# A change to a kernel

A Trainium2 kernel in Tile. Each change is traced through the code before it is run; then its result is given, and at the end why.

## The inputs

From the reference program:

~~~python
kernel_name = 'mk_gnn_ffn_d2_gnn_r8_e9f0b8'
~~~

The reference program's inputs, by name, type and shape:

~~~text
x: float32 [6250, 256]
src: int32 [100000]
dst: int32 [100000]
edge_weight: float32 [100000]
L0_gnn_W1: float32 [256, 256]
L0_gnn_al1: float32 [2, 128]
L0_gnn_ar1: float32 [2, 128]
L0_gnn_b1: float32 [2, 128]
L0_gnn_W2: float32 [256, 256]
L0_gnn_al2: float32 [1, 256]
L0_gnn_ar2: float32 [1, 256]
L0_gnn_b2: float32 [1, 256]
L0_ffn_Wg: float32 [256, 8]
L0_ffn_bg: float32 [8]
L0_ffn_W1: float32 [8, 256, 512]
L0_ffn_b1: float32 [8, 512]
L0_ffn_W2: float32 [8, 512, 256]
L0_ffn_b2: float32 [8, 256]
L1_gnn_W1: float32 [256, 256]
L1_gnn_b1: float32 [256]
L1_gnn_W2: float32 [256, 256]
L1_gnn_b2: float32 [256]
L1_gnn_gamma: float32 [256]
L1_gnn_beta: float32 [256]
L1_ffn_Wr: float32 [256, 8]
L1_ffn_br: float32 [8]
L1_ffn_W1: float32 [8, 256, 512]
L1_ffn_b1: float32 [8, 512]
L1_ffn_W2: float32 [8, 512, 256]
L1_ffn_b2: float32 [8, 256]
L1_ffn_gamma: float32 [256]
L1_ffn_beta: float32 [256]
~~~

## The kernel

This version passes the check below. Parts that the changes do not touch are left out, as marked.

~~~python
import math
from contextlib import ExitStack
import numpy as np
import concourse.bacc as bacc
import concourse.bass as bass
import concourse.bass_utils as bass_utils
import concourse.tile as tile
from concourse import mybir
from concourse._compat import with_exitstack
from concourse.masks import make_identity
F32 = mybir.dt.float32
BF16 = mybir.dt.bfloat16
# ... lines 13 to 15 left out
OP = mybir.AluOpType
# ... lines 17 to 22 left out
P = 128
NP = 125
D = 256
KD = D // P
CH = 17
G = CH * P
TB = 4
TG = 7
TL = 5
# ... lines 32 to 36 left out
def network(ctx: ExitStack, tc: tile.TileContext, a, out, n_nodes: int, n_edges: int):
    nc = tc.nc
    NT = a["x"].shape[0] // NP
    NE, _, F = a["L0_ffn_W1"].shape
    KF = F // P
# ... lines 42 to 46 left out
    const = ctx.enter_context(tc.tile_pool(name="const", bufs=1))
    dram = ctx.enter_context(tc.tile_pool(name="dram", bufs=1, space=DRAM))
    held = ctx.enter_context(tc.tile_pool(name="held", bufs=1))
# ... lines 50 to 67 left out
    pidx = const.tile([P, 1], F32, name="pidx")
# ... lines 69 to 75 left out
    some = held.tile([1, 1], I32, name="some")
# ... lines 77 to 97 left out
        nc.sync.dma_start(t, bass.AP(tensor=ap.tensor, offset=ap.offset, ap=[[0, P], [1, n]]))
        return t
    def edge_ranges():
        CW = -(-n_edges // P)
        with tc.tile_pool(name="rng", bufs=1) as pool, tc.tile_pool(
            name="rng_ps", bufs=2, space=PSUM
        ) as ps:
# ... lines 105 to 125 left out
            after = pool.tile([P, P], F32, name="after")
# ... lines 127 to 161 left out
            nc.vector.scalar_tensor_tensor(
                c(6), bad, float(n_edges), c(6), op0=OP.mult, op1=OP.add
# ... lines 164 to 169 left out
            nc.vector.tensor_scalar(
                more, jg, c(6), None, op0=OP.is_lt, op1=OP.add, accum_out=c(7)
# ... lines 172 to 175 left out
            nc.vector.tensor_scalar(c(14), c(13), -1.0, 1.0, op0=OP.mult, op1=OP.add)
            p = ps.tile([P, 512], F32, name="p")
            nc.tensor.matmul(
                p[:, :NT], c(14).to_broadcast([NT, P]), identf[:NT, :NT], start=True, stop=True
# ... lines 180 to 183 left out
            nc.vector.scalar_tensor_tensor(c(9), c(9), -float(G), c(5), op0=OP.mult, op1=OP.add)
# ... lines 185 to 198 left out
            nc.vector.tensor_scalar(kf, kf, pidx, None, op0=OP.is_le, op1=OP.add, accum_out=tq)
            nc.vector.scalar_tensor_tensor(c0_row, tq, -float(CH), pidx, op0=OP.mult, op1=OP.add)
            nc.vector.tensor_scalar(c0_row, c0_row, 0.0, None, op0=OP.is_equal)
# ... lines 202 to 205 left out
            for g in range(NG):
                nc.vector.tensor_scalar(
                    row_base[:, g : g + 1], tq, float(g * TG * NP), None, op0=OP.add
# ... lines 209 to 213 left out
            for w in range(0, IW, 512):
                step = pool.tile([NT, 512], F32, name="step", bufs=2)
                nc.vector.tensor_scalar(step, it[:, w : w + 512], cum, None, op0=OP.is_ge)
                p = ps.tile([P, 512], F32, name="p")
                nc.tensor.matmul(p[:1, :], ones[:NT, 0:1], step, start=True, stop=True)
# ... lines 219 to 222 left out
                nc.tensor.matmul(p[:1, :], c(11), step, start=True, stop=True)
# ... lines 224 to 236 left out
    def edge_lists():
        R = TG * CH
        with tc.tile_pool(name="lst", bufs=2) as pool, tc.tile_pool(
            name="lst_ps", bufs=2, space=PSUM
        ) as ps:
            for g in range(NG):
# ... lines 243 to 250 left out
                for j, off in enumerate(offs):
                    s = slice(j * CH, (j + 1) * CH)
                    nc.sync.dma_start(
                        raw[s], a["edges"][bass.ds(off, G), :].rearrange("(c p) k -> c p k", p=P)
                    )
                    nc.sync.dma_start(
                        wraw[s], a["edge_weight"][bass.ds(off, G), :].rearrange("(c p) k -> c (p k)", p=P)
                    )
                sf = pool.tile([R, P], F32, name="sf")
                nc.scalar.copy(sf[:rows], raw[:rows, :, 0])
# ... lines 261 to 266 left out
                nc.scalar.copy(db[:rows], df[:rows])
                nc.sync.dma_start(dl_d[t0 * CH : t0 * CH + rows, :], db[:rows])
                pt = ps.tile([P, 4, P], F32, name="pt")
                nc.tensor.matmul(
                    pt[:rows, 3, 0:1], prior[:rows, :rows], df[:rows, P - 1 : P], start=True, stop=True
                )
                for i, v in enumerate((sf, df, wraw)):
                    nc.tensor.transpose(pt[:, i, :rows], v[:rows], identf[:rows, :rows])
# ... lines 275 to 278 left out
                nc.vector.tensor_tensor(new[:rows, 0:1], df[:rows, 0:1], pt[:rows, 3, 0:1], OP.not_equal)
# ... lines 280 to 284 left out
                nc.vector.tensor_copy(src_all[:, s], pt[:, 0, :rows])
                nc.vector.tensor_copy(dl_all[:, s], pt[:, 1, :rows])
                nc.vector.tensor_scalar(w_all[:, s], pt[:, 2, :rows], 0.0, None, op0=OP.max)
# ... lines 288 to 291 left out
    def normalize(pool, outs, ins, keep=None):
        n, p = len(ins), ins[0].shape[0]
        mv = keep if keep is not None else pool.tile([P, TB, 2], F32, name="mv")
        for j, x in enumerate(ins):
            st = pool.tile([P, 6], F32, name="st", bufs=4)
            nc.vector.bn_stats(st[:p], x)
            nc.vector.bn_aggr(mv[:p, j, :], st[:p])
        nc.scalar.activation(mv[:p, :n, 1:2], mv[:p, :n, 1:2], AF.Sqrt, bias=eps[:p])
        nc.vector.reciprocal(mv[:p, :n, 1:2], mv[:p, :n, 1:2])
        for j, (o, x) in enumerate(zip(outs, ins)):
            nc.vector.tensor_scalar(
                o, x, mv[:p, j, 0:1], mv[:p, j, 1:2], op0=OP.subtract, op1=OP.mult
            )
    def transpose_to(xT, ps, ins, func=AF.Copy):
        n, q = len(ins), ins[0].shape[0]
        for k in range(KD):
            pt = ps.tile([P, TB, P], F32, name="pt")
            for j, x in enumerate(ins):
                nc.tensor.transpose(pt[:, j, :q], x[:, k * P : (k + 1) * P], identf[:q, :q])
            nc.scalar.activation(
                xT[:, k, : n * q].rearrange("p (j q) -> p j q", q=q), pt[:, :n, :q], func
# ... lines 313 to 315 left out
    def gat_weights(pool, W, al, ar, H):
# ... lines 317 to 319 left out
        for s, v in enumerate((al, ar)):
            vb = row_to_all(pool, v, f"vb{s}")
            for h in range(H):
                for k in range(KD):
                    pr = pool.tile([P, D], F32, name="pr", bufs=2)
                    nc.vector.tensor_mul(pr[:, :d], wl[:, k, h * d : (h + 1) * d], vb[:, h * d : (h + 1) * d])
                    nc.vector.tensor_reduce(
                        wl[:, k, D + s * H + h : D + s * H + h + 1], pr[:, :d], AX.X, OP.add
                    )
        return wl
    def cur_pools(st):
        return dict(
            rec=st.enter_context(tc.tile_pool(name="e_rec", bufs=1)),
# ... lines 333 to 339 left out
    def gather(pl, table, width, off, base):
        rec = pl["rec"].tile([P, CH, 2], I32, name="rec")
        nc.sync.dma_start(
            rec, a["edges"][bass.ds(off, G), :].rearrange("(p c) k -> p c k", c=CH)
        )
        dl = pl["rec"].tile([P, CH], F32, name="dl")
        nc.vector.tensor_scalar(dl, rec[:, :, 1], base, None, op0=OP.subtract)
        z = pl["z"].tile([P, CH, width], F32, name="z")
        for c in range(CH):
            nc.gpsimd.indirect_dma_start(
                out=z[:, c, :], out_offset=None, in_=table[:, :],
                in_offset=bass.IndirectOffsetOnAxis(ap=rec[:, c, 0:1], axis=0),
            )
        return dl, z
    def sums(pl, dl, weight, z, parts):
        pacc = pl["acc"].tile([P, 512], F32, name="pacc")
        for h, (lo, hi) in enumerate(parts):
            wt = pl["m"].tile([P, CH, P], F32, name="wt", bufs=1)
            for c in range(CH):
                nc.vector.tensor_scalar(
                    wt[:, c, :], iota, dl[:, c : c + 1], weight[:, c, h : h + 1],
                    op0=OP.is_equal, op1=OP.mult,
                )
            for c in range(CH):
                nc.tensor.matmul(
                    pacc[:, lo:hi], wt[:, c, :], z[:, c, lo:hi], start=(c == 0), stop=(c == CH - 1)
                )
        return pacc
    def attend(pl, table, H, off, base, er_t, m_old):
        d = D // H
        w = gat_width(H)
        dl, z = gather(pl, table, w + H, off, base)
        nb = pl["m"].tile([P, CH, P], BF16, name="nb")
        for c in range(CH):
            nc.vector.tensor_scalar(
                nb[:, c, :], iota_b, dl[:, c : c + 1], -BIG, op0=OP.not_equal, op1=OP.mult
            )
        own = pl["m"].tile([P, CH, P], F32, name="own")
        groups = [(c, min(4, CH - c)) for c in range(0, CH, 4)]
        mxp = pl["rec"].tile([P, H, len(groups)], F32, name="mxp")
        for g, (c0, n) in enumerate(groups):
# ... lines 381 to 383 left out
            nc.scalar.activation(
                own[:, c0 : c0 + n, :], po[:, :n, :], AF.Identity, bias=1.0, scale=1.0 / BIG
            )
        for h in range(H):
            for g, (c0, n) in enumerate(groups):
                pm = pl["mx"].tile([P, 4, P], F32, name="pm")
                for j in range(n):
                    c = c0 + j
                    nc.tensor.matmul(pm[:, j, :], nb[:, c, :], identb, start=True, stop=False)
                    nc.tensor.matmul(
                        pm[:, j, :], z[:, c, w + h : w + h + 1].to_broadcast([P, P]), identf,
# ... lines 395 to 399 left out
        nc.vector.tensor_reduce(sm[:, 0:H], mxp, AX.X, OP.max)
# ... lines 401 to 407 left out
        for c in range(CH):
            nc.tensor.matmul(pe[:, c, :], own[:, c, :], em, start=True, stop=True)
        ex = pl["rec"].tile([P, CH, H], F32, name="ex")
        nc.vector.tensor_add(ex, z[:, :, w : w + H], pe[:, :, 0:H])
        nc.vector.scalar_tensor_tensor(ex, ex, SLOPE, ex, op0=OP.mult, op1=OP.max)
        nc.vector.tensor_sub(ex, ex, pe[:, :, H:])
        nc.vector.tensor_scalar(ex, ex, 0.0, None, op0=OP.min)
        nc.scalar.activation(ex, ex, AF.Exp)
        pacc = sums(pl, dl, ex, z, [(h * (d + 1), (h + 1) * (d + 1)) for h in range(H)])
        return pacc, em[:, H:]
    def general(acc, block):
# ... lines 419 to 421 left out
        with tc.For_i(0, any_, 1):
            nc.sync.dma_start(
                acc[0 : NT * NP, :].rearrange("(t p) w -> p t w", p=NP),
                blank[:NP, 0:wa].unsqueeze(1).to_broadcast([NP, NT, wa]),
# ... lines 426 to 428 left out
        with tc.For_i(0, n, 1) as i:
            off = at_edge(item_off[0:1, bass.ds(i, 1)], "it is clamped")
            t = nc.values_load(item_tile[0:1, bass.ds(i, 1)], engines=[DVE, SP], min_val=0,
                               max_val=NT - 1, skip_runtime_bounds_check_because="it is clamped")
            block(off, bass.ds(t, 1))
    def load_sums(pool, acc, w):
        any_ = nc.values_load(some[0:1, 0:1], engines=[SP], min_val=0, max_val=1,
                              skip_runtime_bounds_check_because="it is 0 or 1")
        def load(t):
            old = pool.tile([P, TL, w], F32, name="old", bufs=2)
            at = nc.s_assert_within(NT * NP - any_ * ((NT - t) * NP), min_val=0, max_val=NT * NP)
            rows = acc[bass.ds(at, TL * NP + P - NP), 0:w]
            nc.sync.dma_start(
                old, bass.AP(tensor=rows.tensor, offset=rows.offset, ap=[[w, P], [NP * w, TL], [1, w]])
# ... lines 443 to 447 left out
    def gat_general(H, table, er, acc, m_all):
# ... lines 449 to 451 left out
        with ExitStack() as st:
            pl = cur_pools(st)
            def block(off, ts):
# ... lines 455 to 461 left out
                nc.scalar.activation(fade, fade, AF.Exp)
                old = pl["rec"].tile([P, w], F32, name="old")
                nc.sync.dma_start(old[:NP], sums_of(acc, ts, w))
                for h in range(H):
                    s = slice(h * (d + 1), (h + 1) * (d + 1))
                    nc.vector.scalar_tensor_tensor(
                        old[:NP, s], old[:NP, s], fade[:NP, h : h + 1], pacc[:NP, s], op0=OP.mult, op1=OP.add
# ... lines 469 to 472 left out
    def mean_general(table, acc):
        w = D + 1
        with ExitStack() as st:
            pl = cur_pools(st)
            def block(off, ts):
                cur = pl["rec"].tile([P, 1], F32, name="cur")
                nc.vector.tensor_copy(cur, tile_base[:, ts])
                dl, z = gather(pl, table, w, off, cur)
                wr = pl["rec"].tile([P, CH, 1], F32, name="wr")
                nc.sync.dma_start(
                    wr, a["edge_weight"][bass.ds(off, G), :].rearrange("(p c) k -> p c k", c=CH)
                )
                nc.vector.tensor_scalar(wr, wr, 0.0, None, op0=OP.max)
                pacc = sums(pl, dl, wr, z, [(0, w)])
# ... lines 487 to 497 left out
    def fetch(pool, table, width, t):
        z = pool.tile([P, CH, width], F32, name="z")
        for c in range(CH):
            i = t * CH + c
            nc.gpsimd.indirect_dma_start(
                out=z[:, c, :], out_offset=None, in_=table[:, :],
                in_offset=bass.IndirectOffsetOnAxis(ap=src_all[:, i : i + 1], axis=0),
            )
        return z
    def hot(oh, px, c0, c1):
        n = c1 - c0
        nc.vector.tensor_tensor(
            oh[:, c0:c1], iota_b[:, 0:NP].unsqueeze(1).to_broadcast([P, n, NP]),
            px[:, c0:c1].unsqueeze(2).to_broadcast([P, n, NP]), OP.is_equal,
        )
    def gat_edges(H, table, er, er_d, acc, after):
        d = D // H
        w = gat_width(H)
        HW = CH + 2
        HR = H * HW - 2
        SLOTS = 3
        X, L = 4 * P - 64, 3 * P
        halves = ((0, 9), (9, CH))
        with ExitStack() as st:
            one = st.enter_context(tc.tile_pool(name="one", bufs=1))
            zp = st.enter_context(tc.tile_pool(name="z", bufs=4))
            big = st.enter_context(tc.tile_pool(name="big", bufs=2))
            sml = st.enter_context(tc.tile_pool(name="sml", bufs=3))
            ps = st.enter_context(tc.tile_pool(name="ps", bufs=2, space=PSUM))
            ps_e = st.enter_context(tc.tile_pool(name="ps_e", bufs=1, space=PSUM))
            S = [dict() for _ in range(NT)]
            load_old = load_sums(sml, acc, w)
            slots = []
            for i in range(SLOTS):
                el = one.tile([P, H * HW], F32, name=f"el{i}")
                nc.vector.memset(el, 0.0)
                slots.append(el)
            masks = []
            for i in range(2):
                m = one.tile([HR, TL, 3 * P + 1], BF16, name=f"mask{i}")
                nc.vector.memset(m, -BIG)
                masks.append(m)
            ek = one.tile([NP, NT, 3, H], BF16, name="ek")
            pieces(one, lambda i: ek[:, :, i, :], er[:NP], [NP, NT, H], "ekr")
            def prefetch(t):
                s = S[t]
                if t % TL == 0:
                    m = masks[t // TL % 2]
                    for h in range(H):
                        nc.sync.dma_start(
                            m[h * HW : h * HW + CH],
                            bass.AP(
                                tensor=run_d.tensor, offset=run_d.offset + t * G,
                                ap=[[P, CH], [G, TL], [1, 3 * P + 1]],
                            ),
                        )
                    s["olds"] = load_old(t)
                else:
                    s["olds"] = S[t - 1]["olds"]
                s["old"] = s["olds"][:NP, t % TL, :]
                s["mask"] = masks[t // TL % 2][:, t % TL, :]
                s["dr"] = dr = big.tile([P, CH * P], BF16, name="dr", bufs=3)
                nc.sync.dma_start(
                    dr, bass.AP(tensor=dl_d.tensor, offset=dl_d.offset + t * G, ap=[[0, P], [1, G]])
                )
            def far(t):
                s = S[t]
# ... lines 565 to 593 stand in the diff
                hot(oh, s["pq"][:, X : X + CH], 0, CH)
            def cast(t):
                S[t]["wt"] = wt = big.tile([P, CH, NP], F32, name="wt")
                if H > 1:
                    nc.scalar.copy(wt, S[t]["oh"])
            def scores(t):
                s = S[t]
                el, er3 = slots[t % SLOTS], s["er3"]
                nc.scalar.copy(
                    el.rearrange("p (h c) -> p c h", h=H)[:, 1 : 1 + CH, :], s["z"][:, :, w : w + H]
                )
                pt = s["pq"][:HR, 0 : 3 * P]
                for i in range(3):
                    nc.tensor.transpose(pt[:, i * P : (i + 1) * P], el[:, i : i + HR], identf)
                E = sml.tile([HR, P], F32, name="E")
                nc.vector.tensor_reduce(E, er3.rearrange("r i e -> r e i"), AX.X, OP.add)
                f = sml.tile([HR, 3 * P], F32, name="f", bufs=2)
                nc.vector.tensor_tensor_scan(f, s["mask"][:, 0 : 3 * P], pt, -BIG, op0=OP.add, op1=OP.max)
                g = sml.tile([HR, 2 * P], F32, name="g", bufs=2)
                nc.vector.tensor_tensor_scan(
                    g[:, ::-1], s["mask"][:, 3 * P : P : -1], f[:, 3 * P - 1 : P - 1 : -1], -BIG,
                    op0=OP.add, op1=OP.max,
                )
                v = sml.tile([HR, 2, P], F32, name="v", bufs=2)
                nc.vector.tensor_add(v[:, 0], pt[:, P : 2 * P], E)
# ... lines 619 to 626 stand in the diff
            def scale(t):
                s = S[t]
                z, wt, pq = s["z"], s["wt"], s["pq"]
                for c0, c1 in halves:
                    n = c1 - c0
                    if H == 1:
                        nc.vector.tensor_tensor(
                            wt[:, c0:c1], s["oh"][:, c0:c1],
                            pq[:, L + c0 : L + c1].unsqueeze(2).to_broadcast([P, n, NP]), OP.mult,
                        )
                    else:
                        for h in range(H):
                            zz = z[:, c0:c1, h * (d + 1) : (h + 1) * (d + 1)]
                            x = pq[:, L + h * HW + c0 : L + h * HW + c1]
                            nc.vector.tensor_tensor(
                                zz, zz, x.unsqueeze(2).to_broadcast([P, n, d + 1]), OP.mult
                            )
            def add_up(t, c0, c1):
                if t < 0:
                    return
                s = S[t]
                if c0 == 0:
                    s["pacc"] = ps.tile([P, 512], F32, name="pacc", bufs=1)
                for c in range(c0, c1):
                    nc.tensor.matmul(
                        s["pacc"][:NP, 0:w], s["wt"][:, c, :], s["z"][:, c, 0:w],
                        start=(c == 0), stop=(c == CH - 1),
                    )
            def end(t):
                s = S[t]
                nc.vector.scalar_tensor_tensor(
                    s["old"], s["pacc"][:NP, 0:w], keep[:NP, t : t + 1], s["old"],
                    op0=OP.mult, op1=OP.add,
# ... lines 660 to 705 stand in the diff
            zp = st.enter_context(tc.tile_pool(name="z", bufs=3))
            big = st.enter_context(tc.tile_pool(name="big", bufs=2))
            sml = st.enter_context(tc.tile_pool(name="sml", bufs=3))
            ps = st.enter_context(tc.tile_pool(name="ps", bufs=2, space=PSUM))
            S = [dict() for _ in range(NT)]
            load_old = load_sums(sml, acc, w)
            def prefetch(t):
                s = S[t]
                s["z"] = fetch(zp, table, w, t)
                s["olds"] = load_old(t) if t % TL == 0 else S[t - 1]["olds"]
                s["old"] = s["olds"][:NP, t % TL, :]
                s["after"] = after(t, sml, ps)
            def near(t):
                px = ps.tile([P, 64], F32, name="px")
                nc.scalar.copy(px[:, 0:CH], dl_all[:, t * CH : (t + 1) * CH])
                nc.scalar.copy(px[:, 32 : 32 + CH], w_all[:, t * CH : (t + 1) * CH])
                oh = big.tile([P, CH, NP], BF16, name="oh")
                hot(oh, px, 0, CH)
                S[t]["wt"] = wt = big.tile([P, CH, NP], F32, name="wt")
                nc.vector.tensor_tensor(
                    wt, oh, px[:, 32 : 32 + CH].unsqueeze(2).to_broadcast([P, CH, NP]), OP.mult
                )
            with tc.manual_schedule():
                prefetch(0)
                prefetch(1)
                near(0)
                for t in range(NT + 1):
                    if t < NT:
                        s = S[t]
# ... lines 735 to 740 left out
                        if t + 1 < NT:
                            near(t + 1)
                        nc.vector.scalar_tensor_tensor(
                            s["old"], pacc[:NP, 0:w], keep[:NP, t : t + 1], s["old"], op0=OP.mult, op1=OP.add
                        )
                        s["after"][0](s["old"])
                    if t > 0:
                        S[t - 1]["after"][1]()
                        S[t - 1].clear()
# ... lines 750 to 752 left out
    lists = tc.alloc_tile_pool(name="lists", bufs=1, side="right")
    src_all = lists.tile([P, NT * CH], I32, name="src_all")
    dl_all = lists.tile([P, NT * CH], F32, name="dl_all")
# ... lines 756 to 768 left out
    with tc.tile_pool(name="g1w", bufs=1) as wpool, tc.tile_pool(name="g1", bufs=2) as work, tc.tile_pool(
        name="g1p", bufs=2, space=PSUM
    ) as ps:
# ... lines 772 to 774 left out
        for t0, n in blocks:
# ... lines 776 to 778 left out
            xT = work.tile([P, KD, TB * NP], F32, name="xT")
            transpose_to(xT, ps, [xb[:, j, :] for j in range(n)])
            rows = work.tile([NP, TB, D + 4], F32, name="rows")
            heads = rows[:, :, 0 : D + 2].rearrange("p j (h f) -> p j h f", h=2)
            for j in range(n):
                nc.vector.memset(heads[:, j, :, 0:1], 1.0)
                pz = ps.tile([P, 512], F32, name="pz")
                for k in range(KD):
                    nc.tensor.matmul(
                        pz[:NP, : D + 4], xT[:, k, j * NP : (j + 1) * NP], wl[:, k, :],
                        start=(k == 0), stop=(k == KD - 1),
                    )
                nc.scalar.copy(
                    heads[:, j, :, 1:], pz[:NP, 0:D].rearrange("p (h f) -> p h f", h=2)
                )
                nc.vector.tensor_copy(rows[:, j, D + 2 :], pz[:NP, D : D + 2])
                nc.vector.tensor_copy(er1[:NP, t0 + j, :], pz[:NP, D + 2 : D + 4])
# ... lines 796 to 800 left out
        for v, k in ((er1_d, 6), (er2_d, 3)):
            nc.sync.dma_start(
                v[:, :, CH:, :].rearrange("t k c e -> t k (c e)"),
                none.unsqueeze(1).to_broadcast([NT, k, 2 * P]),
            )
        nc.sync.dma_start(x2_d[NT * NP :, :], blank[: P - NP, 0:D])
        for v in (sums1, sums2, sums3):
            nc.sync.dma_start(
                v[NT * NP : (NT + TL) * NP, :].rearrange("(j p) w -> p j w", p=NP),
                blank[:NP, 0 : v.shape[1]].unsqueeze(1).to_broadcast([NP, TL, v.shape[1]]),
# ... lines 811 to 813 left out
    with tc.tile_pool(name="g2w", bufs=1) as wpool:
# ... lines 815 to 819 left out
        def after1(t, sums, sml, ps):
# ... lines 821 to 826 left out
            for h in range(2):
                f = slice(h * d, (h + 1) * d)
                nc.vector.scalar_tensor_tensor(
                    hb[:, f], v[:, h, 1:], rs[:, h : h + 1], b1[:NP, f], op0=OP.mult, op1=OP.add
                )
            hT = sml.tile([P, KD, NP], F32, name="hT")
            def turn():
                pz = ps.tile([P, 512], F32, name="pz")
                pt = pz[:, 0 : KD * NP].rearrange("p (k q) -> p k q", k=KD)
                for k in range(KD):
                    nc.tensor.transpose(pt[:, k, :], hb[:, k * P : (k + 1) * P], identf[:NP, :NP])
                nc.scalar.activation(hT, pt, AF.Relu)
            def table_rows():
                pz = ps.tile([P, 512], F32, name="pz")
                for k in range(KD):
                    nc.tensor.matmul(
                        pz[:NP, : D + 2], hT[:, k, :], wl[:, k, :], start=(k == 0), stop=(k == KD - 1)
                    )
                r = out_rows[t // TL % 2]
                nc.scalar.copy(r[:, t % TL, 1:], pz[:NP, 0 : D + 2])
                if t % TL == TL - 1:
                    t0 = t + 1 - TL
                    to = table2[t0 * NP : (t + 1) * NP, :].rearrange("(j p) w -> p j w", p=NP)
# ... lines 850 to 856 stand in the diff
    EC = -(-N // P) + 1
    NC = 512
    MB = 2 * N // P + NE
    assert NE * EC + NE <= NC and MB <= P
    xn_d = dram.tile([N, D], F32, name="xn_d")
    y_d = dram.tile([2 * N + NC * P, D], F32, name="y_d")
    mix = tc.alloc_tile_pool(name="mix", bufs=1, side="right")
    nc.sync.dma_start(y_d[2 * N : 2 * N + P - NP, :], blank[: P - NP, 0:D])
    free = mix.tile([P, NE], F32, name="free")
    nc.vector.tensor_scalar(free, iota[:, :NE], float(EC * P), None, op0=OP.mult)
    with tc.tile_pool(name="g3w", bufs=1) as wpool, tc.tile_pool(name="g3p", bufs=1, space=PSUM) as ps_l:
# ... lines 868 to 873 left out
        nc.vector.tensor_scalar(less, iota, pidx, None, op0=OP.is_gt)
        col_i = wpool.tile([P, NE * EC], I32, name="col_i")
        nc.gpsimd.iota(col_i, pattern=[[P, NE * EC]], base=0, channel_multiplier=0)
        col_f = wpool.tile([P, NE * EC], F32, name="col_f")
# ... lines 878 to 882 left out
        listed = ps_l.tile([P, 512], F32, name="listed")
        batch = {}
        def after2(t, sums, sml, ps):
            if t % TL == 0:
                xb = sml.tile([NP, TL, D], F32, name="xb", bufs=2)
                nc.sync.dma_start(xb, x_in[:, t : t + TL, :])
                nc.vector.tensor_add(xb, xb, gb2[:NP].unsqueeze(1).to_broadcast([NP, TL, D]))
                batch[t // TL] = xb, sml.tile([NP, TL, D], F32, name="xn", bufs=2)
            xs, xns = batch[t // TL]
            x2, xn = xs[:, t % TL, :], xns[:, t % TL, :]
# ... lines 893 to 903 stand in the diff
                mv = sml.tile([NP, 2], F32, name="mv", bufs=2)
# ... lines 905 to 910 stand in the diff
                    rows = slice((t + 1 - TL) * NP, (t + 1) * NP)
                    for to, v in ((x2_d, xs), (xn_d, xns)):
                        to = to[rows, :].rearrange("(j p) d -> p j d", p=NP)
# ... lines 914 to 926 stand in the diff
                gs = sml.tile([NP, NE], F32, name="gs", bufs=2)
                nc.scalar.copy(gs, pg)
                top = sml.tile([NP, 8], F32, name="top", bufs=2)
                nc.vector.max(top, gs)
                at = sml.tile([NP, 8], U32, name="at", bufs=2)
                nc.vector.max_index(at, top, gs)
                e2 = sml.tile([NP, 2], F32, name="e2", bufs=2)
                nc.vector.tensor_copy(e2, at[:, 0:2])
                nc.vector.tensor_tensor(
                    pick[:, 0:2, :], iota[:NP, :NE].unsqueeze(1).to_broadcast([NP, 2, NE]),
                    e2.unsqueeze(2).to_broadcast([NP, 2, NE]), OP.is_equal,
# ... lines 938 to 944 stand in the diff
                nc.vector.tensor_add(at_row, free[:NP], pr[:NP, 0:NE])
                pos = sml.tile([NP, 2], F32, name="pos", bufs=2)
                for s in range(2):
                    nc.vector.scalar_tensor_tensor(
                        pick[:, s, :], pick[:, s, :], 1.0, at_row, op0=OP.mult, op1=OP.mult,
                        accum_out=pos[:, s : s + 1],
                    )
                nc.vector.tensor_add(free, free, pr[:, NE:])
                within = sml.tile([NP, 2], I32, name="within", bufs=2)
                nc.vector.tensor_copy(within, pos)
                nc.vector.tensor_single_scalar(within, within, P - 1, OP.bitwise_and)
                nc.vector.tensor_sub(pos, pos, within)
                nc.vector.tensor_tensor(
                    low, iota[:NP].unsqueeze(1).to_broadcast([NP, 2, P]),
                    within.unsqueeze(2).to_broadcast([NP, 2, P]), OP.is_equal,
                )
                for s in range(2):
                    nc.vector.tensor_scalar(
                        high[:, s, :], col_f[:NP], pos[:, s : s + 1], node[:NP, s, t : t + 1],
                        op0=OP.is_equal, op1=OP.mult,
                    )
# ... lines 966 to 975 stand in the diff
        nc.vector.tensor_copy(found[:, 0 : NE * EC], listed[:, 0 : NE * EC])
    with tc.tile_pool(name="f1w", bufs=1) as wpool, tc.tile_pool(name="f1x", bufs=3) as work, tc.tile_pool(
        name="f1p", bufs=2, space=PSUM
    ) as ps:
        w1 = wpool.tile([P, NE, KD, F], F32, name="w1")
        w2 = wpool.tile([P, NE, KF, D], F32, name="w2")
        for e in range(NE):
            nc.sync.dma_start(w1[:, e], a["L0_ffn_W1"][e].rearrange("(k p) f -> p k f", p=P))
            nc.scalar.dma_start(w2[:, e], a["L0_ffn_W2"][e].rearrange("(k p) f -> p k f", p=P))
# ... lines 985 to 988 left out
        own = wpool.tile([P, NC], F32, name="own")
        nc.vector.tensor_copy(own, own_i)
# ... lines 991 to 993 left out
        nc.vector.tensor_mul(own, own, lone)
        nc.vector.scalar_tensor_tensor(rows[:, :, 1], found, -1.0, own, op0=OP.add, op1=OP.add)
        nc.vector.tensor_scalar(lone, found, N + 0.5, float(N), op0=OP.is_gt, op1=OP.mult)
        nc.vector.tensor_sub(found, found, lone)
        nc.vector.tensor_scalar(rows[:, :, 0], found, -1.0, 0.0, op0=OP.add, op1=OP.max)
        upto = wpool.tile([P, P], F32, name="upto")
        nc.vector.tensor_scalar(upto, iota, pidx, None, op0=OP.is_ge)
        after = wpool.tile([P, P], F32, name="after")
# ... lines 1002 to 1006 left out
            p = ps.tile([P, 512], F32, name="py")
# ... lines 1008 to 1011 left out
        nc.vector.tensor_scalar(c(1), pidx[:NE], float(EC * P), None, op0=OP.mult)
        nc.vector.tensor_sub(c(0), c(0), c(1))
        jr_i = wpool.tile([NE, EC], I32, name="jr_i")
        nc.gpsimd.iota(jr_i, pattern=[[P, EC]], base=0, channel_multiplier=0)
        jr = wpool.tile([NE, EC], F32, name="jr")
        nc.vector.tensor_copy(jr, jr_i)
        nc.vector.tensor_scalar(
            jr, jr, c(0), None, op0=OP.is_lt, op1=OP.add, accum_out=c(2)
        )
        to_col(3, upto[:NE, :NE], c(2))
        nc.vector.tensor_scalar(c(1), pidx[:NE], float(EC), None, op0=OP.mult)
# ... lines 1023 to 1025 left out
        nc.vector.tensor_scalar(c(6), c(3), -1.0, float(NE * EC), op0=OP.mult, op1=OP.add)
        nc.vector.scalar_tensor_tensor(
            c(5), c(6), identf[:NE, NE - 1 : NE], c(5), op0=OP.mult, op1=OP.add
        )
        nc.vector.tensor_sub(c(5), c(5), c(4))
        step = wpool.tile([NE, P], F32, name="step")
        nc.vector.tensor_scalar(step, iota[:NE, :], c(3), None, op0=OP.is_ge)
        p = ps.tile([P, 512], F32, name="py")
        nc.tensor.matmul(p[:1, :P], ones[:NE, 0:1], step, start=True, stop=True)
        blk_e = wpool.tile([1, P], I32, name="blk_e")
        nc.vector.tensor_scalar(blk_e, p[:1, :P], float(NE - 1), None, op0=OP.min)
        p = ps.tile([P, 512], F32, name="py")
        nc.tensor.matmul(p[:1, :P], c(5), step, start=True, stop=True)
# ... lines 1039 to 1041 left out
        def collect(b):
# ... lines 1043 to 1048 left out
            nc.vector.tensor_copy(r, rows[:, bass.ds(at, 1), :].rearrange("p o k -> p (o k)"))
            v["x"] = x = work.tile([P, D], F32, name="x", bufs=6)
            nc.gpsimd.indirect_dma_start(
                out=x, out_offset=None, in_=xn_d[:, :],
                in_offset=bass.IndirectOffsetOnAxis(ap=r[:, 0:1], axis=0),
            )
        def turn(b):
# ... lines 1056 to 1058 left out
            pt = ps.tile([P, KD, P], F32, name="pt")
            for k in range(KD):
                nc.tensor.transpose(pt[:, k, :], v["x"][:, k * P : (k + 1) * P], identf)
            v["xT"] = xT = work.tile([P, KD, P], F32, name="xT")
            nc.vector.tensor_copy(xT, pt)
            e = nc.values_load(blk_e[0:1, b : b + 1], engines=[PE, DVE], min_val=0, max_val=NE - 1,
                               skip_runtime_bounds_check_because="it is clamped")
            v["one"] = one = bass.ds(e, 1)
        def first(b):
# ... lines 1068 to 1071 left out
            for k in range(KD):
                nc.tensor.matmul(
                    ph, v["xT"][:, k, :], w1[:, v["one"], k, :].rearrange("p o f -> p (o f)"),
# ... lines 1075 to 1079 left out
        def turn_back(b):
# ... lines 1081 to 1083 left out
            pq = ps.tile([P, KF, P], F32, name="pq")
            for f in range(KF):
                nc.tensor.transpose(pq[:, f, :], v["h"][:, f * P : (f + 1) * P], identf)
            v["hT"] = hT = work.tile([P, KF, P], F32, name="hT")
            nc.scalar.copy(hT, pq)
        def second(b):
# ... lines 1090 to 1092 left out
            py = ps.tile([P, 512], F32, name="py")
# ... lines 1094 to 1100 left out
            i = nc.gpsimd.indirect_dma_start(
                out=y_d[:, :], out_offset=bass.IndirectOffsetOnAxis(ap=v["rows"][:, 1:2], axis=0),
# ... lines 1103 to 1106 left out
            v.clear()
        for b in range(4):
            collect(b)
        turn(0)
        for b in range(MB + 2):
            collect(b + 4)
            turn(b + 1)
# ... lines 1114 to 1118 left out
    with tc.tile_pool(name="f1c", bufs=2) as work:
        for t0 in range(0, NT, TL):
            lo, hi = t0 * NP, (t0 + TL) * NP
            v = []
            for name, src, r0 in (("x2", x2_d, lo), ("ya", y_d, lo), ("yb", y_d, N + lo)):
                v.append(work.tile([P, TL, D], F32, name=name, bufs=3))
                nc.sync.dma_start(
                    v[-1], bass.AP(tensor=src.tensor, offset=src.offset + r0 * D, ap=[[D, P], [NP * D, TL], [1, D]])
# ... lines 1127 to 1132 left out
            mv = mv3[:, t0 : t0 + TL, :]
            st = work.tile([NP, TL, 6], F32, name="st")
            for j in range(TL):
                nc.vector.bn_stats(st[:, j, :], x3[:, j, :])
                nc.vector.bn_aggr(mv[:, j, :], st[:, j, :])
            rstd = work.tile([NP, TL, 1], F32, name="rstd")
            nc.scalar.activation(mv[:, :, 1:2], mv[:, :, 1:2], AF.Sqrt, bias=eps[:NP])
            nc.vector.reciprocal(rstd, mv[:, :, 1:2])
            for j in range(TL):
                nc.vector.tensor_scalar(
                    rows[:, j, 0:D], x3[:, j, :], mv[:, j, 0:1], rstd[:, j, :], op0=OP.subtract, op1=OP.mult
                )
            to = table3[lo:hi, :].rearrange("(j p) w -> p j w", p=NP)
# ... lines 1146 to 1151 left out
    with tc.tile_pool(name="f2w", bufs=1) as wpool:
# ... lines 1153 to 1159 left out
        with tc.tile_pool(name="f2p", bufs=1, space=PSUM) as ps:
            pt = ps.tile([P, P], F32, name="pt")
            nc.tensor.transpose(pt[:, :KD], b1r, identf[:KD, :KD])
            nc.vector.tensor_copy(b1, pt[:, :KD])
# ... lines 1164 to 1167 left out
        def after3(t, sml, ps):
# ... lines 1169 to 1172 left out
            def network(sums):
# ... lines 1174 to 1178 left out
                pt = ps.tile([P, KD, P], F32, name="pt", bufs=1)
                for k in range(KD):
                    nc.tensor.transpose(pt[:, k, :NP], ag[:, k * P : (k + 1) * P], identf[:NP, :NP])
                aT = sml.tile([P, KD, NP], F32, name="aT")
                nc.scalar.copy(aT, pt[:, :, :NP])
# ... lines 1184 to 1192 left out
                py = ps.tile([P, 512], F32, name="py", bufs=1)
# ... lines 1194 to 1200 left out
                mv = sml.tile([NP, 1, 2], F32, name="mv1")
                normalize(sml, [yb], [yb], keep=mv)
                nc.vector.tensor_mul(yb, yb, gamma[:NP])
                nc.vector.scalar_tensor_tensor(yb, yb, mv3[:, t, 0:1], beta[:NP], op0=OP.add, op1=OP.add)
                nc.vector.scalar_tensor_tensor(
                    yb, x4[:, 0:D], mv3[:, t, 1:2], yb, op0=OP.mult, op1=OP.add
                )
                nc.sync.dma_start(x5_d[rows, :], yb)
                mv = sml.tile([NP, 1, 2], F32, name="mv2")
                normalize(sml, [x6], [yb], keep=mv)
                nc.sync.dma_start(x6_d[rows, :], x6)
            def turn():
                pt = ps.tile([P, KD, P], F32, name="pt", bufs=1)
                for k in range(KD):
                    nc.tensor.transpose(pt[:, k, :NP], x6[:, k * P : (k + 1) * P], identf[:NP, :NP])
                nc.scalar.copy(x6T[:, :, rows], pt[:, :, :NP])
                real = min((t + 1) * NP, n_nodes)
                nc.vector.tensor_reduce(colsum[:, :, t : t + 1], x6T[:, :, t * NP : real], AX.X, OP.add)
            return network, turn
        mean_edges(table3, sums3, after3)
    lists.release()
    with tc.tile_pool(name="f3w", bufs=1) as wpool, tc.tile_pool(name="f3", bufs=2) as work, tc.tile_pool(
        name="f3p", bufs=2, space=PSUM
    ) as ps, tc.tile_pool(name="f3h", bufs=3, space=PSUM) as ps_h:
# ... lines 1225 to 1231 left out
        nc.vector.tensor_reduce(mean, colsum, AX.X, OP.add)
        nc.vector.tensor_scalar(mean, mean, 1.0 / n_nodes, None, op0=OP.mult)
        py = ps.tile([P, 512], F32, name="py")
# ... lines 1235 to 1238 left out
        def softmax(v, n, name):
            m = wpool.tile([1, 2], F32, name=name)
            nc.vector.tensor_reduce(m[:, 0:1], v, AX.X, OP.max)
            nc.vector.tensor_scalar(v, v, m[:, 0:1], None, op0=OP.subtract)
            nc.scalar.activation(v, v, AF.Exp)
            nc.vector.tensor_reduce(m[:, 1:2], v, AX.X, OP.add)
# ... lines 1245 to 1254 left out
        nc.vector.tensor_scalar(load, load, capacity, -1.0, op0=OP.mult, op1=OP.add)
        nc.vector.tensor_mul(load, load, over)
        nc.vector.tensor_scalar(load, load, 1.0, None, op0=OP.add)
# ... lines 1258 to 1261 left out
        at = wpool.tile([1, 8], U32, name="at")
        nc.vector.max_index(at, top, lg)
        gate = wpool.tile([1, 2], F32, name="gate")
        nc.vector.tensor_copy(gate, top[:, 0:2])
        softmax(gate, 2, "sm3")
        py = ps.tile([P, 512], F32, name="py")
        nc.tensor.matmul(py[:, :2], ones[0:1, :], gate, start=True, stop=True)
# ... lines 1269 to 1275 left out
        for s in range(2):
            e = nc.values_load(ati[0:1, s : s + 1], engines=[SP], min_val=0, max_val=NE - 1,
                               skip_runtime_bounds_check_because="it is the index of one of NE values")
            one = bass.ds(e, 1)
# ... lines 1280 to 1284 left out
            pt = ps.tile([P, 512], F32, name="py")
            nc.tensor.transpose(pt[:, :KF], b1r, identf[:KF, :KF])
            nc.vector.tensor_copy(b1[:, s * KF : (s + 1) * KF], pt[:, :KF])
            nc.vector.tensor_scalar(w2[:, s], w2[:, s], gates[:, s : s + 1], None, op0=OP.mult)
            nc.vector.tensor_scalar(b2[:, s], b2[:, s], gate[:, s : s + 1], None, op0=OP.mult)
        nc.vector.tensor_add(b2[:, 0], b2[:, 0], b2[:, 1])
        n_pad = NT * NP
        for c0 in range(0, n_pad, TB * P):
# ... lines 1293 to 1311 left out
                py = ps.tile([P, 512], F32, name="py")
# ... lines 1313 to 1319 left out
            for q in sorted({q for _, q in parts}):
                own = [yb[:q, j, :] for j, r in parts if r == q]
                normalize(work, own, own)
            for j, q in parts:
# ... lines 1324 to 1326 left out
                lo = c0 + j * P
                q = min(q, n_nodes - lo)
                if q > 0:
                    nc.sync.dma_start(out[lo : lo + q, :], yb[:q, j, :])
# ... lines 1331 to 1353 left out
~~~

## The check

Each version is built for the chip and then run in the instruction-level simulator with its race detector on. The run must end, and the outputs must be finite and agree with the reference within bounds. A version can fail by a data race, a semaphore race, a deadlock, NaN or inf, wrong values, a read of memory that it has not written, or a refusal by the build. The simulator fills memory that was never written with NaN and refuses most reads of bytes that still belong to an earlier tile. Tile gives a tile its slot at its first write; tiles of one tag take their slots in the order in which the code first writes them, while other ready work may be reordered; a deadlock over slots is found when the kernel is built.

## Change 1, to the kernel above

~~~diff
--- before.py
+++ after.py
@@ -565,29 +565,33 @@
                 s["pq"] = pq = ps.tile([P, 512], F32, name="pq")
                 nc.scalar.copy(pq[:, X : X + CH], dl_all[:, t * CH : (t + 1) * CH])
                 nc.scalar.copy(pq[:NP, X + CH : X + CH + 1], pidx[:NP])
-                own = big.tile([NP, CH * P], BF16, name="own")
+                s["own"] = own = big.tile([NP, CH * P], BF16, name="own")
                 nc.vector.tensor_tensor(
                     own, s["dr"][:NP], pq[:NP, X + CH : X + CH + 1].to_broadcast([NP, CH * P]), OP.is_equal
                 )
-                e6 = sml.tile([3 * H, CH * P], BF16, name="e6", bufs=2)
-                for lo, hi in ((0, 1536), (1536, CH * P)):
-                    pe = ps_e.tile([3 * H, 1536], F32, name="pe")
-                    for c in range(lo, hi, 512):
-                        n = min(512, hi - c)
-                        nc.tensor.matmul(
-                            pe[:, c - lo : c - lo + n], ek[:, t].rearrange("p i h -> p (i h)"),
-                            own[:, c : c + n], start=True, stop=True,
-                        )
-                    nc.scalar.copy(e6[:, lo:hi], pe[:, 0 : hi - lo])
-                nc.sync.dma_start(er_d[t, :, 0:CH, :].rearrange("k c e -> k (c e)"), e6)
-                s["er3"] = er3 = sml.tile([HR, 3, P], BF16, name="er3")
-                nc.sync.dma_start(
-                    er3,
-                    bass.AP(
-                        tensor=er_d.tensor, offset=er_d.offset + t * 3 * H * HW * P,
-                        ap=[[P, HR], [H * HW * P, 3], [1, P]],
-                    ),
-                )
+                s["e6"] = sml.tile([3 * H, CH * P], BF16, name="e6", bufs=1)
+            def far_rows(t, lo, hi):
+                if t >= NT:
+                    return
+                s = S[t]
+                pe = ps_e.tile([3 * H, 1536], F32, name="pe")
+                for c in range(lo, hi, 512):
+                    n = min(512, hi - c)
+                    nc.tensor.matmul(
+                        pe[:, c - lo : c - lo + n], ek[:, t].rearrange("p i h -> p (i h)"),
+                        s["own"][:, c : c + n], start=True, stop=True,
+                    )
+                nc.scalar.copy(s["e6"][:, lo:hi], pe[:, 0 : hi - lo])
+                if hi == CH * P:
+                    nc.sync.dma_start(er_d[t, :, 0:CH, :].rearrange("k c e -> k (c e)"), s["e6"])
+                    s["er3"] = er3 = sml.tile([HR, 3, P], BF16, name="er3")
+                    nc.sync.dma_start(
+                        er3,
+                        bass.AP(
+                            tensor=er_d.tensor, offset=er_d.offset + t * 3 * H * HW * P,
+                            ap=[[P, HR], [H * HW * P, 3], [1, P]],
+                        ),
+                    )
             def near(t):
                 s = S[t]
                 s["oh"] = oh = big.tile([P, CH, NP], BF16, name="oh")
@@ -619,8 +623,10 @@
                 nc.vector.tensor_add(v[:, 1], g[:, 0:P], E)
                 nc.vector.scalar_tensor_tensor(v, v, SLOPE, v, op0=OP.mult, op1=OP.max)
                 nc.vector.tensor_sub(v[:, 0], v[:, 0], v[:, 1])
-                s["ex"] = ex = sml.tile([HR, P], F32, name="ex")
-                nc.scalar.activation(ex, v[:, 0], AF.Exp)
+                s["v"] = v
+            def expo(t):
+                S[t]["ex"] = ex = sml.tile([HR, P], F32, name="ex")
+                nc.scalar.activation(ex, S[t]["v"][:, 0], AF.Exp)
             def back(t):
                 s = S[t]
                 nc.tensor.transpose(s["pq"][:, L : L + HR], s["ex"], identf[:HR, :HR])
@@ -660,46 +666,55 @@
                 )
                 s["after"] = after(t, s["old"], sml, ps)
             def step(t, i):
+                t -= (2, 2, 3, 4, 5, 6)[i]
                 if 0 <= t < NT and S[t]["after"][i]:
                     S[t]["after"][i]()
             with tc.manual_schedule():
                 for t in range(3):
                     S[t]["z"] = fetch(zp, table, w + H, t)
                     prefetch(t)
-                far(0)
+                for t in range(2):
+                    far(t)
+                    far_rows(t, 0, 1536)
+                    far_rows(t, 1536, CH * P)
                 near(0)
-                far(1)
-                for t in range(NT + 2):
+                for t in range(NT + 6):
                     here = t < NT
                     p = t - 1 if t <= NT else -1
                     if t + 3 < NT:
                         prefetch(t + 3)
+                    if t + 2 < NT:
+                        far(t + 2)
+                    if here:
+                        scores(t)
+                    add_up(p, 0, 4)
+                    far_rows(t + 2, 0, 1536)
+                    if here:
+                        expo(t)
+                    step(t, 0)
+                    add_up(p, 4, 8)
+                    far_rows(t + 2, 1536, CH * P)
+                    step(t, 5)
+                    step(t, 2)
+                    add_up(p, 8, 11)
+                    if here:
+                        back(t)
+                    if t + 1 < NT:
+                        near(t + 1)
+                    step(t, 1)
+                    step(t, 3)
+                    add_up(p, 11, 14)
+                    step(t, 4)
                     if here:
                         cast(t)
-                        scores(t)
-                    step(t - 2, 0)
-                    add_up(p, 0, 4)
-                    step(t - 2, 1)
-                    add_up(p, 4, 8)
-                    if here:
-                        back(t)
-                    step(t - 2, 2)
-                    add_up(p, 8, 12)
-                    if t + 1 < NT:
-                        near(t + 1)
-                    step(t - 2, 3)
-                    add_up(p, 12, CH)
-                    if here:
                         scale(t)
-                    step(t - 2, 4)
+                    add_up(p, 14, CH)
                     if 0 <= p:
                         end(p)
-                    if t + 2 < NT:
-                        far(t + 2)
                     if t + 3 < NT:
                         S[t + 3]["z"] = fetch(zp, table, w + H, t + 3)
-                    if 0 <= t - 2:
-                        S[t - 2].clear()
+                    if 0 <= t - 6:
+                        S[t - 6].clear()
     def mean_edges(table, acc, after):
         w = D + 1
         with ExitStack() as st:
@@ -850,7 +865,7 @@
                     for q in (slice(0, 112), slice(112, NP)):
                         nc.sync.dma_start(to[q], r[q, :, 0 : D + 2])
                     nc.scalar.copy(er2[:NP, t0 : t + 1, :], r[:, :, D + 2 :])
-            return turn, None, table_rows, None, None
+            return turn, None, table_rows, None, None, None
         gat_edges(2, table1, er1, er1_d, sums1, after1)
     gat_general(1, table2, er2, sums2, m_all)
     N = NT * NP
@@ -893,11 +908,7 @@
             rs = sml.tile([NP, 1], F32, name="rs")
             nc.vector.tensor_scalar(rs, sums[:, 0:1], 1e-30, None, op0=OP.max)
             nc.vector.reciprocal(rs, rs)
-            xT = sml.tile([P, KD, NP], F32, name="xT", bufs=2)
-            pick = sml.tile([NP, 3, NE], F32, name="pick", bufs=2)
-            low = sml.tile([NP, 2, P], F32, name="low", bufs=2)
-            high = sml.tile([NP, 2, NE * EC], F32, name="high", bufs=1)
-            pz = []
+            own = {}
             def add():
                 nc.vector.scalar_tensor_tensor(x2, sums[:, 1:], rs, x2, op0=OP.mult, op1=OP.add)
                 st = sml.tile([NP, 6], F32, name="st", bufs=2)
@@ -905,6 +916,9 @@
                 nc.vector.bn_stats(st, x2)
                 nc.vector.bn_aggr(mv, st)
                 nc.scalar.activation(mv[:, 1:2], mv[:, 1:2], AF.Sqrt, bias=eps[:NP])
+                own["mv"] = mv
+            def norm():
+                mv = own["mv"]
                 nc.vector.reciprocal(mv[:, 1:2], mv[:, 1:2])
                 nc.vector.tensor_scalar(xn, x2, mv[:, 0:1], mv[:, 1:2], op0=OP.subtract, op1=OP.mult)
                 if t % TL == TL - 1:
@@ -914,13 +928,16 @@
                         for q in (slice(0, 112), slice(112, NP)):
                             nc.sync.dma_start(to[q], v[q])
             def turn():
-                pz.append(ps.tile([P, 512], F32, name="pz", bufs=1))
-                pt = pz[0][:, 0 : KD * NP].rearrange("p (k q) -> p k q", k=KD)
+                pz = ps.tile([P, 512], F32, name="pz", bufs=1)
+                pt = pz[:, 0 : KD * NP].rearrange("p (k q) -> p k q", k=KD)
+                own["xT"] = xT = sml.tile([P, KD, NP], F32, name="xT", bufs=2)
                 for k in range(KD):
                     nc.tensor.transpose(pt[:, k, :], xn[:, k * P : (k + 1) * P], identf[:NP, :NP])
                 nc.scalar.copy(xT, pt)
             def gate():
-                pg = pz[0][:NP, 256 : 256 + NE]
+                xT = own["xT"]
+                own["pick"] = pick = sml.tile([NP, 3, NE], F32, name="pick", bufs=2)
+                pg = ps.tile([P, 512], F32, name="pz", bufs=1)[:NP, 0:NE]
                 for k in range(KD):
                     nc.tensor.matmul(pg, xT[:, k, :], wg[:, k, :], start=(k == 0), stop=False)
                 nc.tensor.matmul(pg, ones[0:1, :NP], bg, start=False, stop=True)
@@ -938,7 +955,10 @@
                 )
                 nc.vector.tensor_add(pick[:, 2, :], pick[:, 0, :], pick[:, 1, :])
             def rank():
-                pr = pz[0][:, 272 : 272 + 2 * NE]
+                pick = own["pick"]
+                own["low"] = low = sml.tile([NP, 2, P], F32, name="low", bufs=2)
+                own["high"] = high = sml.tile([NP, 2, NE * EC], F32, name="high", bufs=2)
+                pr = ps.tile([P, 512], F32, name="pz", bufs=1)[:, 0 : 2 * NE]
                 nc.tensor.matmul(pr[:NP, 0:NE], less[:NP, :NP], pick[:, 2, :], start=True, stop=True)
                 nc.tensor.matmul(pr[:, NE:], ones[:NP, :], pick[:, 2, :], start=True, stop=True)
                 at_row = sml.tile([NP, NE], F32, name="at_row", bufs=2)
@@ -966,10 +986,10 @@
             def enter():
                 for s in range(2):
                     nc.tensor.matmul(
-                        listed[:, 0 : NE * EC], low[:, s, :], high[:, s, :],
+                        listed[:, 0 : NE * EC], own["low"][:, s, :], own["high"][:, s, :],
                         start=(t + s == 0), stop=(t + s == NT),
                     )
-            return add, turn, gate, rank, enter
+            return add, norm, turn, gate, rank, enter
         gat_edges(1, table2, er2, er2_d, sums2, after2)
         found = mix.tile([P, NC], F32, name="found")
         nc.vector.memset(found[:, NE * EC :], 0.0)
~~~

### Trace

1. Hunks in order.
- `far` is split. `far` keeps the `pq` and `own` writes and creates `e6` (tag now `bufs=1`). `far_rows` holds the `pe` matmuls, the `e6` copies and the two `er_d` DMAs.
- `scores` stores `s["v"]`, and `expo` does the Exp into `ex`.
- `step` subtracts (2, 2, 3, 4, 5, 6). The loop runs to NT + 6, `far(t + 2)` moves from near the end of a trip to near its top, `cast` moves late, and clearing moves to t - 6.
- `after1` returns six entries: turn, None, table_rows and three None.
- `after2` uses the dict `own`, splits `add` into `add` and `norm`, and takes a fresh one-bank `pz` in each of `turn`, `gate` and `rank`. `high` goes to two slots.

2. `e6`, `pe`, `own`. `own(t+2)` is written in trip t and takes the slot of `own(t)`, whose readers, `far_rows(t)`, were written in trip t-2 (or before the loop). `pe` is 1536 fp32, three banks, one slot. The first half is filled by 3 × 512 and copied out, the second by 512 + 128 = 640. `e6` in one slot waits for the previous DMA out of it. Both halves are written before that DMA, under `if hi == CH * P`. No cycle arises here.

3. `er3`, three slots. `far_rows(t+2, 1536, ...)` writes `er3(t+2)` in trip t, in the slot of `er3(t-1)`. Its reader is `scores(t-1)`, a trip earlier. `scores(0)` and `scores(1)` find theirs filled by the prologue calls. Closed.

4. `dr`, three slots. `prefetch(t+3)` in trip t takes the slot of `dr(t)`, read by `far(t)` in trip t-2. In trip 0, `dr(0)` was read by the prologue's `far(0)`. Closed.

5. `pq`. `far` runs `s["pq"] = pq = ps.tile([P, 512], F32, name="pq")` in a pool opened with `name="ps", bufs=2`, so the tag has two one-bank slots. The first write is `nc.scalar.copy(pq[:, X : X + CH], ...)`. The later users of `pq(t)`, outside `far(t)`, are:
- `near(t)`: `hot(oh, s["pq"][:, X : X + CH], 0, CH)`;
- `scores(t)`: transposes into `s["pq"][:HR, 0 : 3 * P]` and the reads of `pt`;
- `back(t)`: the transpose into `s["pq"][:, L : L + HR]`;
- `scale(t)`: reads of `pq[:, L + ...]`.

In the old order `far(t + 2)` followed `scale(t)`, so `pq(t)` was finished when `pq(t+2)` asked for its slot. How many are alive in the new order?

6. By hand. The prologue's `far(0)` gives `pq(0)` slot 0, and `far(1)` gives `pq(1)` slot 1. Trip 0 runs `prefetch(3)`, then `far(2)`. Its ScalarE copy is the first write of `pq(2)` and needs slot 0, which is released only after the last access of `pq(0)`, in `scale(0)`. Written after it in the same trip are `scores(0)`, `back(0)` and `scale(0)`. A middle trip, t = 7, has `pq(7)`, `pq(8)` and `pq(9)` wanted at once, two of them with slots. The last trip with the call, t = NT - 3, is the same.

7. Could the rest of trip 0 go ahead? `scores(0)` begins with a ScalarE copy into `el`, written behind the blocked copy on that engine. The TensorE transposes read `el`, the scans read the transposes, `expo(0)` is ScalarE work, `back(0)` reads `ex`, and `scale(0)` reads what `back(0)` wrote. The Trainium skill's PSUM page says that ScalarE's queue is strict FIFO. With the written order kept, the copy into `pq(2)` waits for `scale(0)`, and `scale(0)` waits for ScalarE instructions queued behind that copy. That is a closed cycle.

8. Could a reordering dissolve it? Nothing in `scores(0)` through `scale(0)` needs data from `far(2)`, so a free scheduler could pull them ahead. The loop stands under `with tc.manual_schedule():`, whose name and hand-laid interleaving say that the written order is kept. No printed line shows its implementation, so a doubt remains. A third `pq` slot does not exist: in the first layer `pq` 2, `pacc` 1, `pz` 2 and `pe` 3 already make 8 banks, and no `bufs=` on the `pq` line differs.

9. The other lifetimes, briefly.
- `v`: two slots, `scores(t)` and `expo(t)` in one trip.
- `oh`: `near(t+1)` takes the slot of `oh(t-1)`, last read in trip t-1.
- `wt(t)`: takes the slot of `wt(t-2)`, whose `add_up` ended in trip t-1.
- `z(t+3)`: fetched after `add_up(t-1)` is complete, four slots.
- `old`: batch b is loaded in trip 5b-3. Batch b-2 has last tile 5b-6, whose `add` runs in trip 5b-4, before it.

10. `after2` stages for tile u: `add` and `norm` in trip u+2, `turn` u+3, `gate` u+4, `rank` u+5, `enter` u+6.
- `xT`: `turn(u+1)` comes before `gate(u)` in trip u+4, two slots.
- `pick`: `gate(u+1)` comes before `rank(u)` in trip u+5, two slots.
- `low` and `high`: `step(t, 5)` precedes `step(t, 4)`, so two slots are ample.
- Each `pz` is filled and drained inside one function, so the single bank turns over.
- `enter` for tile NT-1 falls in trip NT+5, the last; `S[t - 6].clear()` follows it. `listed` starts at t + s = 0 and stops at NT, in tile order.
- The second layer's banks are `listed` 1, `pq` 2, `pacc` 1, `pz` 1, `pe` 3: eight.

11. `after1`: `hb` is written at `end(u)` in trip u+1, `turn` runs in u+2 and `table_rows` in u+3. `hT` has the pool's three slots. Indices 1, 3, 4 and 5 are guarded by `S[t]["after"][i]`. The allocation line of `hb` is left out.

12. Weighing: the one fault found is the two-slot `pq` tag asked for a third live tile in trip 0 of the first `gat_edges` call, ahead of every later stage. The cycle does not depend on timing while the written order is kept, and would be met while building. The forecast is a slot deadlock; the remaining chance is that the scheduler moves `scores(0)` to `scale(0)` ahead of `far(2)`.

Verdict before the run: it deadlocks (chance of passing: 9 in 100).

### Result

The version deadlocked.

~~~text
DeadlockException: Deadlock detected!
Tile pq_2232 (needed by I-2233, InstTensorCopy from kernel.py::566) is waiting for a slot of tag 'pq' (without tag= or offset=, a tile's tag is its name) of pool 'ps' (bufs=2); all of that tag's slots are held by pq_2192, pq_2210.
Tile z_2400 (needed by I-2403, InstDMACopy from kernel.py::502) is waiting for a slot of tag 'z' (without tag= or offset=, a tile's tag is its name) of pool 'z' (bufs=4); all of that tag's slots are held by z_2026, z_2084, z_2138, z_2276.
If the tiles on a line above must be live at the same time, raise bufs= for their tag or give some of them another tag.
  line 1370, in kernel: with tile.TileContext(nc) as tc:
~~~

## Trying a fix

Steps 6 and 7 found this: pq_2232 is the tile of far(2), written at line 566, and pq_2192 and pq_2210 are those of far(0) and far(1). The z_2400 line follows from it: z(4) waits for add_up(0), which the stall blocks.

~~~diff
--- before.py
+++ after.py
@@ -563,10 +563,7 @@
             def far(t):
                 s = S[t]
-                s["pq"] = pq = ps.tile([P, 512], F32, name="pq")
-                nc.scalar.copy(pq[:, X : X + CH], dl_all[:, t * CH : (t + 1) * CH])
-                nc.scalar.copy(pq[:NP, X + CH : X + CH + 1], pidx[:NP])
                 s["own"] = own = big.tile([NP, CH * P], BF16, name="own")
                 nc.vector.tensor_tensor(
-                    own, s["dr"][:NP], pq[:NP, X + CH : X + CH + 1].to_broadcast([NP, CH * P]), OP.is_equal
+                    own, s["dr"][:NP], pidx[:NP].to_broadcast([NP, CH * P]), OP.is_equal
                 )
                 s["e6"] = sml.tile([3 * H, CH * P], BF16, name="e6", bufs=1)
@@ -595,4 +592,6 @@
             def near(t):
                 s = S[t]
+                s["pq"] = pq = ps.tile([P, 512], F32, name="pq")
+                nc.scalar.copy(pq[:, X : X + CH], dl_all[:, t * CH : (t + 1) * CH])
                 s["oh"] = oh = big.tile([P, CH, NP], BF16, name="oh")
                 hot(oh, s["pq"][:, X : X + CH], 0, CH)
~~~

far needs no pq once own reads pidx directly, the same values from SBUF. near(t+1) then first writes pq(t+1) in trip t, after scale(t-1), so two slots suffice and the eight banks stay. z frees one tile per trip. The new risks are the broadcast read of pidx from SBUF and a fault in the later stages of after1 or after2 that the deadlock hid; recounting their slots shows none. Chance of passing: 88 in 100.

The patched version passed the check.

The pass confirms that `pq`, first written in `near`, fits its two slots and that `own` may read `pidx` from SBUF; the patched version was not run on a chip. It cures the fault and keeps the new interleaving. It gives up copying `dl_all` ahead in `far` and reading the node index from PSUM. "recounting their slots shows none" rests for `hb` on a left-out allocation line, and no run tested each moved stage alone.

## Why change 1 failed

The deciding rule is that a tile takes its slot at its first write and, when all slots of its tag are held, waits there until an earlier tile of the tag is released. It comes from the stated check. The kernel before the change was protected because it called `far(t + 2)` after `scale(t)`, the last reader of the tile whose slot was wanted.

On a chip. The build stops while the instructions are being ordered, so no program exists and nothing reaches a chip.

The trace in hindsight. The verdict before the run was right. Steps 5 to 7 decided it and hold. Step 8 left open whether `tc.manual_schedule()` keeps the written order; the result shows that enough order is kept for the cycle to close. Step 11 noted that the allocation line of `hb` is left out; the patched version's pass shows that no deadlock lay there. The z line of the message was not foreseen.

To carry over. When a software-pipelined stage is moved earlier in a loop whose written order is kept, count for each of its tags the tiles between first write and last use at the new place against `bufs`. Then check whether the release sits behind the blocked write, for example on the same engine or, as with `scale(0)` here, on another engine through data made by instructions queued behind that write.
